# A change to a kernel

A Trainium2 kernel in raw Bass. Each change is traced through the code before it is run; then its result is given, and at the end why.

## The inputs

From the reference program:

~~~python
kernel_name = 'mk_flamingo_gated_d1_seqx_r8_c02e26'
~~~

The reference program's inputs, by name, type and shape:

~~~text
x: float32 [8, 128, 256]
ctx_2048: float32 [8, 128, 256]
mask_Bx1x2048_fk1: float32 [8, 1, 256]
g_xattn: float32 [1]
g_ffn: float32 [1]
L0_xattn_Wq: float32 [128, 128]
L0_xattn_bq: float32 [128]
L0_xattn_Wk: float32 [128, 128]
L0_xattn_bk: float32 [128]
L0_xattn_Wv: float32 [128, 128]
L0_xattn_bv: float32 [128]
L0_ffn_gate_w: float32 [64, 256]
L0_ffn_experts_w1: float32 [64, 176, 256]
L0_ffn_experts_w2: float32 [64, 256, 176]
L0_ffn_shared_gate_up: float32 [704, 256]
L0_ffn_shared_down: float32 [256, 352]
~~~

## The kernel

This version passes the check below. Parts that the changes do not touch are left out, as marked.

~~~python
import concourse.bass as bass
from concourse import mybir
from contextlib import ExitStack
def build_gated_block(nc, x, ctx_in, mask, g_xattn, g_ffn, wq, bq, wk, bk, wv, bv, gate, w_pair, w_main, w_tail, sgu, sd, out):
    F32, F32R, F16, U32, I32 = (mybir.dt.float32, mybir.dt.float32r, mybir.dt.float16, mybir.dt.uint32,
                                mybir.dt.int32)
    ALU, ACT, AX = mybir.AluOpType, mybir.ActivationFunctionType, mybir.AxisListType
    P = 128
    B, T = x.shape[1], x.shape[2]
    H, D = 16, 8
    TC = T // P
    E = gate.shape[2]
    K = 6
    OVER = 2
    TILES = E + OVER
    NT = B * P
    INNER, TAIL = 176, 48
    W1 = TC * INNER
    WE = W1 + T
    WP = 2 * WE + T
    WR = 16
    SC = sd.shape[1]
# ... lines 23 to 25 left out
    ROOT = float(D) ** 0.5
    HP = H // 2
    LANES = 8
    MASK_LANE = 4
    AROWS = P - 2
    RB = 4
# ... lines 32 to 38 stand in the diff
            return es.enter_context(nc.sbuf_tensor(name, shape, dt))
        def sem(name):
            return es.enter_context(nc.semaphore(name))
        q_parts = nc.dram_tensor("q_parts", [B, 2, P, T], F32).ap()
# ... lines 43 to 49 stand in the diff
        o_n = sb("o_n", [P, TC, P])
        w_sb = sb("w_sb", [P, 3, P])
# ... lines 52 to 60 left out
        ident = sb("ident", [P, P])
# ... lines 62 to 73 left out
        v8 = sb("v8", [P, B, 8])
        i8 = sb("i8", [P, B, 8], U32)
# ... lines 76 to 81 stand in the diff
        slot_f = sb("slot_f", [P, K])
# ... lines 83 to 96 stand in the diff
        extra = sb("extra", [E, 1])
        o_beg = sb("o_beg", [E, 1])
        o_end = sb("o_end", [E, 1])
        NOV = NT * K // (P + 1)
# ... lines 101 to 106 left out
        s_idx = sb("s_idx", [P, 8], U32)
        g_off = sb("g_off", [P, B + 1, E])
        sgu_sb = sb("sgu_sb", [P, TC, 2, SC, P])
        sd_sb = sb("sd_sb", [P, SC, T])
        with ExitStack() as attention:
# ... lines 112 to 115 left out
            for n in (2, 0, 1):
                for name, st, heads in (("q_st", q_st, H), ("k_st", k_st, HP)):
                    st[n] = attention.enter_context(nc.sbuf_tensor(f"{name}{n}", [P, heads, T], F32R))
            vals = attention.enter_context(nc.sbuf_tensor("vals", [P, B * TC, P], F32))
            v_pad = attention.enter_context(nc.sbuf_tensor("v_pad", [P, 2, TC, H, 32], F32))
# ... lines 121 to 127 stand in the diff
        rows = sb("rows", [P, RR, 2, RW])
        xe = sb("xe", [P, 2, 2 * TC, P])
# ... lines 130 to 136 stand in the diff
        s_gg = mask_bc[:, 1024:2048].rearrange("p (r n) -> p r n", r=2)
        def ps(name, banks):
            return es.enter_context(nc.psum_tensor(name, [P, 512 * banks], F32))
# ... lines 140 to 142 left out
        bank = [b0[:, :], b1[:, :], score[0][:, 0:512], score[0][:, 512:1024], score[1][:, 0:512],
                score[1][:, 512:1024], b6[:, :], b7[:, :]]
        ld_wk, ld_wq, ld_wv, ld_g, ld_small, ld_mask, ld_turn, ld_gate, ld_shared = [sem(n) for n in (
            "ld_wk", "ld_wq", "ld_wv", "ld_g", "ld_small", "ld_mask", "ld_turn", "ld_gate", "ld_shared")]
        ld_x, ld_ctx, ld_bc = [[sem(f"{n}{i}") for i in range(2)] for n in ("ld_x", "ld_ctx", "ld_bc")]
        ident_done, v_proj, lows_p = sem("ident_done"), sem("v_proj"), sem("lows_p")
        consts = sem("consts")
        zeroed = [sem(f"zeroed{n}") for n in range(3)]
        zero_col = sem("zero_col")
        dv = sem("dv")
        pl = sem("pl")
        pool_steps = sem("pool_steps")
        var_done, rstd_done, normed = sem("var_done"), sem("rstd_done"), sem("normed")
        proj = sem("proj")
# ... lines 157 to 164 left out
        a_done, max_done, b_done, exp_done, pv_done, os_done, t_ready, nm_done, v_ready, on_done, x1_done = [
            sem(n) for n in ("a_done", "max_done", "b_done", "exp_done", "pv_done", "os_done", "t_ready",
                             "nm_done", "v_ready", "on_done", "x1_done")]
        tanh_g = sem("tanh_g")
        z_row_done, slots_zeroed = sem("z_row_done"), sem("slots_zeroed")
        over_at, blank_done, patched, v_patched = [sem(n) for n in ("over_at", "blank_done", "patched", "v_patched")]
        sel_own, sel_least, v_own, v_least = [sem(n) for n in ("sel_own", "sel_least", "v_own", "v_least")]
        v_at = sem("v_at")
        var2_done, rstd2_done, top_done = [sem(n) for n in ("var2_done", "rstd2_done", "top_done")]
        tok_normed, xt_done = [sem(n) for n in ("tok_normed", "xt_done")]
        soft, softd, chosen_done, placed, dispatched, cnt_ready, lim_done, beg_in, beg_ready, plan_in, plan_ready, plan_done = [
            sem(n) for n in ("soft", "softd", "chosen_done", "placed", "dispatched", "cnt_ready", "lim_done", "beg_in",
                             "beg_ready", "plan_in", "plan_ready", "plan_done")]
        sg_ready, sth_done, sh_done, sdn_ready = [sem(n) for n in (
            "sg_ready", "sth_done", "sh_done", "sdn_ready")]
        acc_done = sem("acc_done")
        idx, xpose, xe_done, s1, th_done, hs_done, s2, y_done = [sem(n) for n in (
            "idx", "xpose", "xe_done", "s1", "th_done", "hs_done", "s2", "y_done")]
        w_in = [sem(f"w_in{n}") for n in range(WR)]
        rows_in = [sem(f"rows_in{n}") for n in range(RR)]
# ... lines 185 to 194 stand in the diff
        BACK = LAG + 27
        NP = NA // 2
# ... lines 197 to 219 left out
                events.setdefault(16 * b + place, []).append(("place", b, 0))
        STEPS = max(events) + 1
# ... lines 222 to 227 stand in the diff
        def low_done(j):
            return (lows, j + 1) if j < 2 else (lows_p, j - 1)
# ... lines 230 to 243 left out
        L_ROWS, L_LOAD, L_X, L_S1 = RR, WR - 1, 2, 1
        PAIRS = TILES // 2
        class Pair:
            def __init__(self, v):
                self.v = self.r = v
            def tile(self, i):
                return 2 * self.v + i
            def over(self):
                return self.v >= E // 2
            def use(self, ring):
                return self.v // ring
        def experts(eng, stages, over_values=None):
            for n in range(-max(L_ROWS, L_LOAD), PAIRS):
                if n == PAIRS - 1 - L_LOAD and over_values:
                    over_values()
                for lead, f in stages:
                    if 0 <= n + lead < PAIRS:
                        f(Pair(n + lead))
        def y_ring(e, i):
            return 2 * (e.r % 2) + i
        def y_bank(e, i):
            return bank[(5, 6, 1, 2)[2 * (e.r % 2) + i]][:, 0:T]
        def w_inner(slot, i, k, tail=False):
            at = i * WE + k * INNER + (P if tail else 0)
# ... lines 268 to 272 left out
        def up_bank(j):
            return 3 + 2 * (j % 2)
# ... lines 275 to 289 stand in the diff
            for k in range(K):
                last = eng.tensor_scalar(eq[:, k, :], iota_e[:, :], xn[:, b, T + k:T + k + 1], 1.0,
                                         ALU.is_equal, ALU.mult)
            link(last)
            link(eng.tensor_tensor(esum[:, :, :], eq[:, 0:3, :], eq[:, 3:6, :], ALU.add))
            link(eng.tensor_tensor(esum[:, 0, :], esum[:, 0, :], esum[:, 1, :], ALU.add))
            eng.tensor_tensor(chosen[:, b, :], esum[:, 0, :], esum[:, 2, :], ALU.add).then_inc(chosen_done, 1)
        flat_mask = mask.rearrange("(o b) t -> o (b t)", o=1)
        def q_lane(s, lane, u):
            heads = q_st[s][:, :, :].bitcast(F32).rearrange("p h t -> p (h t)")
            return heads[lane:P:LANES, u * HP * T:(u + 1) * HP * T]
# ... lines 301 to 320 left out
        def _(sp):
# ... lines 322 to 325 left out
            def load_masks(b):
                s, use = b % 3, stack_in[b % 3]
# ... lines 328 to 330 left out
                at = slice(MASK_LANE, MASK_LANE + 4 * LANES, LANES)
# ... lines 332 to 416 left out
            with sp.If(n_over > OVER):
                with sp.Fori(0, n_over - OVER) as i:
# ... lines 419 to 423 left out
                    sp.wait_ge(v_patched, 16 * i + 16)
                    sp.dma_start(rows[:, 0, 0, :], slots[bass.ds(e * CAP + c * P, P), :]).then_inc(v_rows, 16)
# ... lines 426 to 438 stand in the diff
            def link(ins):
                n[0] += 1
                ins.then_inc(pl, 1)
                pool.wait_ge(pl, n[0])
            def deviation(part, lo, hi):
                pool.wait_ge(var_done, part + 1)
# ... lines 445 to 456 left out
            pool.tensor_tensor(mask_hl[:, 2:4, :], twice, mask_hl[:, 0:2, :].bitcast(F32), ALU.subtract).then_inc(aug, 1)
            pool.tensor_tensor(mask_hl[:, 5:8:2, :], twice_k, mask_hl[:, 4:8:2, :].bitcast(F32), ALU.subtract).then_inc(aug, 1)
            pool.memset(k_st[1][:, :, :].bitcast(F32), 1.0).then_inc(zeroed[1], 1)
            link(pool.memset(ident[:], 0.0))
            link(pool.affine_select(out=ident[:], in_=ident[:], compare_op=ALU.not_equal, fill=1.0, base=0,
                                    pattern=[[-1, P]], channel_multiplier=1))
            pool.sem_inc(ident_done, 1)
            pool.memset(ones16[:], 1.0).then_inc(consts, 1)
            link(pool.memset(tri[:], 1.0))
            link(pool.affine_select(out=tri[:], in_=tri[:], compare_op=ALU.is_gt, fill=0.0, base=0,
                                    pattern=[[1, P]], channel_multiplier=-1))
            link(pool.memset(tri_f[:], 1.0))
            link(pool.affine_select(out=tri_f[:], in_=tri_f[:], compare_op=ALU.is_gt, fill=0.0, base=0,
                                    pattern=[[1, E]], channel_multiplier=-1))
            link(pool.memset(ones_f[:], 1.0))
            deviation(1, 2, B)
            link(pool.memset(v_pad[:, :, :, :, :], 0.0))
# ... lines 474 to 488 stand in the diff
            def lower(j):
                pool.wait_ge(highs, j + 1)
                if j >= RB:
                    pool.wait_ge(parts_out[j - RB], PARTS_OUT[j % 2])
                pool.tensor_tensor(low[:, j % RB, :], full[:, j % RB, :], high[:, j % RB, :].bitcast(F32), ALU.subtract).then_inc(lows_p, 1)
# ... lines 494 to 501 left out
            def dispatch(b):
# ... lines 503 to 505 left out
                for k in range(K):
                    pool.sem_inc(pool_steps, 1)
                    pool.indirect_dma_start(
                        out=slots, out_offset=bass.IndirectOffsetOnAxis(ap=slot_u[:, b, k:k + 1], axis=0),
                        in_=xn[:, b, :], in_offset=None, bounds_check=E * CAP - 1,
                        oob_is_err=False).then_inc(dispatched, 16)
# ... lines 512 to 521 left out
            for b in range(B):
# ... lines 523 to 525 left out
                pool.tensor_scalar(xn[:, b, 0:T], x_sb[:, b, :], mv[:, b, 0:1], rstd[:, b:b + 1],
                                   ALU.subtract, ALU.mult).then_inc(tok_normed, 1)
# ... lines 528 to 534 left out
            dispatch(B - 1)
            def scatter(e):
# ... lines 537 to 548 stand in the diff
                    out=slots, out_offset=bass.IndirectOffsetOnAxis(ap=g_idx[:, i:i + 1], axis=0),
                    in_=blank[:, :], in_offset=None, bounds_check=E * CAP - 1, oob_is_err=False).then_inc(done, 16)
# ... lines 551 to 559 left out
            for r in range(4):
                pool.wait_ge(y_out[r], 16 * ((TILES - r + 3) // 4))
            pool.sem_inc(v_free, 1)
            with pool.If(n_over > OVER):
                with pool.Fori(0, n_over - OVER) as i:
                    pool.wait_ge(v_at, i + 1)
                    patch(OVER, v_patched)
                    pool.wait_ge(v_idx, i + 1)
                    pool.sem_inc(pool_steps, 1)
# ... lines 569 to 577 stand in the diff
                pool.nop()
            pool.sem_inc(scattered, 1)
        @block.scalar
        def _(act):
# ... lines 582 to 584 left out
            act.dma_start(mask_bc[:, 0:2 * T], flat_mask[:, 0:2 * T].to_broadcast([P, 2 * T])).then_inc(ld_bc[0], 16)
            act.dma_start(mask_r[:, :], mask.rearrange("b (s p) -> (b s) p", p=P)).then_inc(ld_turn, 16)
            act.wait_ge(zero_col, 1)
            act.activation(q_st[1][:, :, :].rearrange("p h t -> p (h t)"),
                           zeros[:, :].to_broadcast([P, H * T]), ACT.Copy).then_inc(zeroed[1], 1)
            act.wait_ge(ld_ctx[0], 16)
            act.wait_ge(ld_wq, 16)
            act.dma_start(x_sb[:, 2:B, :], x[:, 2:B, :]).then_inc(ld_x[1], 16)
            def higher(j):
# ... lines 594 to 596 left out
                act.activation(high[:, j % RB, :], full[:, j % RB, :], ACT.Copy).then_inc(highs, 1)
# ... lines 598 to 603 left out
            act.dma_start(mask_bc[:, 2 * T:B * T], flat_mask[:, 2 * T:B * T].to_broadcast([P, (B - 2) * T])).then_inc(ld_bc[1], 16)
            act.dma_start(w_sb[:, 2, :], wv).then_inc(ld_wv, 16)
            act.dma_start(bv_sb[:, :], bv.to_broadcast([P, P])).then_inc(ld_wv, 16)
# ... lines 607 to 609 left out
            act.dma_start(g_sb[:, 0:1], g_xattn.to_broadcast([P, 1])).then_inc(ld_g, 16)
            act.dma_start(g_sb[:, 1:2], g_ffn.to_broadcast([P, 1])).then_inc(ld_g, 16)
# ... lines 612 to 617 left out
            def shared_tanh(j):
                act.wait_ge(sg_ready, j + 1)
                if j >= 2:
                    act.wait_ge(sh_done, j - 1)
                n_p = S_PART[j % SC]
# ... lines 623 to 629 stand in the diff
                                  z_row.rearrange("p (o w) -> p o w", o=1).to_broadcast([P, 4, RW])).then_inc(slots_zeroed, 16)
                if a == TANH_AT:
# ... lines 632 to 638 left out
                for kind, b, c in events.get(a - 1, []):
                    tb = bank[t_bank[(kind, b, c)]]
                    if kind == "max":
# ... lines 642 to 644 left out
                        act.activation(nm[:, b % 2, 0, :], tb[0:H, 0:T], ACT.Copy, scale=-1.0).then_inc(nm_done, 1)
                    if kind == "tokens":
                        act.wait_ge(t_ready, t_index[(kind, b, c)] + 1)
                        act.activation(xt[:, :, b * P:(b + 1) * P], tb[:, 0:TC * P].rearrange("p (k n) -> p k n", k=TC),
                                       ACT.Copy).then_inc(xt_done, 1)
                gq = group_of(a - 1)
                if gq is not None:
# ... lines 652 to 655 left out
                    act.activation(o_sb[:, b % 2, g, :], bank[6][:, 0:T], ACT.Copy).then_inc(os_done, 1)
                p = pair_of(a)
                if p is not None:
                    act.wait_ge(b_done, p + 1)
                    if p >= 4:
# ... lines 661 to 668 stand in the diff
                    act.wait_ge(s1, e.v - 1)
                act.activation(xe[:, e.r % 2, :, :], bank[7 * (e.r % 2)].rearrange("p (k n) -> p k n", n=P),
                               ACT.Copy).then_inc(xe_done, 1)
            def tanh(e):
                act.wait_ge(s1, e.v + 1)
                if not first(e, 2):
# ... lines 675 to 691 stand in the diff
                act.wait_ge(y_out[r], 16 * ((TILES - r + 3) // 4))
            with act.If(n_over > OVER):
                with act.Fori(0, n_over - OVER) as i:
                    act.wait_ge(v_x, i + 1)
                    act.activation(xe[:, 0, 0:TC, :], bank[0][:, 0:TC * P].rearrange("p (k n) -> p k n", k=TC),
                                   ACT.Copy).then_inc(v_xe, 1)
                    act.wait_ge(v_s1, i + 1)
                    act.activation(th[:, 0, 0:P], bank[3][:, 0:P], ACT.Tanh, scale=0.5)
# ... lines 700 to 717 stand in the diff
            def link(ins):
                n[0] += 1
                ins.then_inc(dv, 1)
                dve.wait_ge(dv, n[0])
            def variances(lo, hi):
# ... lines 723 to 728 left out
                dve.tensor_scalar(var[:, lo:hi], mv[:, lo:hi, 1], EPS, None, ALU.add).then_inc(var_done, 1)
            def normalize(bs):
                for b in bs:
                    dve.tensor_scalar(xn[:, b, 0:T], x_sb[:, b, :], mv[:, b, 0:1], rstd[:, b:b + 1],
                                      ALU.subtract, ALU.mult).then_inc(normed, 1)
# ... lines 734 to 765 left out
            def shared_hidden(j):
                nb, c = divmod(j, SC)
                n_p = S_PART[c]
                g_ps, u_ps = bank[up_bank(j)][0:n_p, :], bank[up_bank(j) + 1][0:n_p, :]
                dve.wait_ge(sth_done, j + 1)
                link(dve.scalar_tensor_tensor(s_gg[0:n_p, j % 2, :], s_th[0:n_p, j % 2, :], 1.0, g_ps, ALU.add, ALU.mult))
# ... lines 772 to 778 stand in the diff
                    dve.wait_ge(slots_zeroed, 16 * (E // 4))
                link(dve.tensor_tensor(prod[:, :, :], eq[:, :, :],
                                       tb[:, 0:E].rearrange("p (o e) -> p o e", o=1).to_broadcast([P, K, E]), ALU.mult))
                link(dve.tensor_reduce(slot_f[:, :], prod[:, :, :], AX.X, ALU.add))
                dve.scalar_tensor_tensor(slot_u[:, b, 0:K], xn[:, b, T:T + K], float(CAP), slot_f[:, :],
                                         ALU.mult, ALU.add).then_inc(placed, 1)
            for a in range(STEPS + 2):
# ... lines 786 to 791 left out
                for kind, b, c in events.get(a - 1, []):
# ... lines 793 to 796 left out
                    if kind == "max":
                        dve.wait_ge(nm_done, 2 * b + 1)
                        dve.scalar_tensor_tensor(nm[:, b % 2, 1, :], tb[0:H, 0:T], -1.0, nm[:, b % 2, 0, :].bitcast(F32),
                                                 ALU.mult, ALU.subtract).then_inc(nm_done, 1)
                    elif kind == "out":
                        src = tb.rearrange("p (h r) -> p h r", r=32)
                        link(dve.reciprocal(rz[:, :], src[:, :, D]))
                        dve.scalar_tensor_tensor(o_n[:, c, :].rearrange("p (h d) -> p h d", d=D), src[:, :, 0:D],
                                                 mask_c[:, b * TC + c:b * TC + c + 1],
                                                 rz[:, :].rearrange("p (h o) -> p h o", o=1).to_broadcast([P, H, D]),
                                                 ALU.mult, ALU.mult).then_inc(on_done, 1)
# ... lines 808 to 812 left out
                        take_projection(b, tb)
                    elif kind == "router":
# ... lines 815 to 822 stand in the diff
                        dve.scalar_tensor_tensor(x_sb[:, b, :], tb[:, 0:T], tg[:, 0:1], x_sb[:, b, :],
                                                 ALU.mult, ALU.add).then_inc(x1_done, 1)
                if a < NA:
# ... lines 826 to 829 left out
                    dve.tensor_reduce(mx[:, b % 2, :, h % 2 * HP + h // 2], bank[a_bank[a]].rearrange("p (c s) -> p c s", c=TC),
                                      AX.X, ALU.max).then_inc(max_done, 1)
                b, phase = divmod(a - BACK - 1, 16)
                if phase == 0 and 0 <= b < B:
                    dve.wait_ge(x1_done, b + 1)
                    link(dve.bn_stats(stats[:, b, :], x_sb[:, b, :]))
                    link(dve.bn_aggr(mv[:, b, :], stats[:, b, :]))
# ... lines 837 to 843 stand in the diff
            shared_hidden(0)
            shared_hidden(1)
# ... lines 846 to 860 stand in the diff
                link(dve.tensor_scalar(c_tmp[:, :], c128[:, :], n_e[:, 0:1], None, ALU.is_lt))
                dve.tensor_reduce(extra[:, :], c_tmp[:, :], AX.X, ALU.add).then_inc(beg_in, 1)
            def spans(_):
# ... lines 864 to 869 left out
                dve.tensor_tensor(t_c2[:, :], t_c[:, :], t_in[:, :], ALU.mult).then_inc(plan_in, 1)
            def take_plan(_):
                dve.wait_ge(plan_ready, 1)
                src = bank[2][0:1, 16:16 + 2 * NOV + 1]
                dve.tensor_copy(plan[0:1, 0:NOV], src[:, 0:NOV])
                dve.tensor_scalar(plan[0:1, NOV:2 * NOV], src[:, NOV:2 * NOV], float(B), None, ALU.add)
                dve.tensor_copy(plan[0:1, 2 * NOV:2 * NOV + 1], src[:, 2 * NOV:2 * NOV + 1]).then_inc(plan_done, 1)
# ... lines 877 to 893 left out
            def load_plan():
                for i in range(OVER):
                    e = dve.value_load(plan[0:1, i:i + 1], min_val=0, max_val=E - 1)
# ... lines 897 to 911 stand in the diff
                for i in range(2):
                    if not first(e, 4):
                        dve.wait_ge(y_out[y_ring(e, i)], 16 * (e.use(2) - 1))
                    select(r, i, expert_of(e, i, over_e), over_lim[i] if e.over() else e.tile(i), (2 * e.r + i) % 8,
                           e.tile(i) + 1, sel_own, sel_least, idx)
# ... lines 917 to 919 left out
            def hidden(e):
# ... lines 921 to 923 left out
                t, h, to = th[:, e.r % 2, :], bank[3 + e.r % 2], hs[:, e.r % 2, :]
                dve.scalar_tensor_tensor(to[:, 0:2 * P], t[:, 0:2 * P], 1.0, h[:, 0:2 * P], ALU.add, ALU.mult)
                for i in range(2):
                    part = slice(64 * i, 64 * i + 64)
# ... lines 928 to 932 left out
            for r in range(4):
                dve.wait_ge(y_out[r], 16 * ((TILES - r + 3) // 4))
            with dve.If(n_over > OVER):
                with dve.Fori(0, n_over - OVER) as i:
# ... lines 937 to 941 left out
                    select(0, 0, e, c * E + e, 0, i + 1, v_own, v_least, v_idx)
                    dve.wait_ge(v_th, i + 1)
                    dve.scalar_tensor_tensor(hs[:, 0, 0:P], th[:, 0, 0:P], 1.0, bank[3][:, 0:P], ALU.add, ALU.mult)
                    dve.scalar_tensor_tensor(hs[0:64, 0, 2 * P:3 * P], th[0:64, 0, 2 * P:3 * P], 1.0,
                                             bank[3][0:64, 2 * P:3 * P], ALU.add, ALU.mult).then_inc(v_hs, 1)
# ... lines 947 to 965 stand in the diff
            tr = nc.tensor.transpose
            def t_taken(kind, b, c):
# ... lines 968 to 970 left out
            def project(j, tb):
# ... lines 972 to 974 left out
                src = (ctx_sb if k_side else xn)[:, c:c + 2, 0:T]
# ... lines 976 to 994 left out
            def ring_drained():
                for use in ring_uses[-3:]:
                    pe.wait_ge(*ring_freed(*use))
            def shared_up(j):
# ... lines 999 to 1006 left out
                for half in range(2):
                    for k in range(TC):
                        last = mm(bank[up_bank(j) + half][0:S_PART[c], :], sgu_sb[:, k, half, c, 0:S_PART[c]],
                                  xt[:, k, nb * 512:(nb + 1) * 512], start=(k == 0), stop=(k == TC - 1))
                last.then_inc(sg_ready, 1)
# ... lines 1012 to 1022 stand in the diff
                    last = mm(tb[:, 0:E], (tri if b2 == b else ones16)[:, :], chosen[:, b2, :],
                              start=(b2 == 0), stop=(b2 == b))
# ... lines 1025 to 1139 left out
            def transpose_rows(e):
# ... lines 1141 to 1144 left out
                for i in range(2):
                    for k in range(TC):
                        at = (i * TC + k) * P
# ... lines 1148 to 1165 left out
            def second_product(e):
                slot = e.r % WR
                pe.wait_ge(hs_done, e.v + 1)
                if first(e, 1):
                    pe.wait_ge(sh_done, 2 * SC)
                elif first(e, 2):
                    pe.wait_ge(plan_done, 1)
                else:
                    pe.wait_ge(y_done, e.tile(0) - 2)
                for i in range(2):
                    mm(y_bank(e, i), hs[:, e.r % 2, i * P:(i + 1) * P], w_outer(slot, i), start=True, stop=False)
                    mm(y_bank(e, i), hs[:, e.r % 2, (2 + i) * P:(3 + i) * P], w_outer(slot, i, True),
                       start=False, stop=True).then_inc(s2, 1)
# ... lines 1179 to 1187 stand in the diff
            with pe.If(n_over > OVER):
                with pe.Fori(0, n_over - OVER) as i:
                    pe.wait_ge(v_rows, 16 * i + 16)
                    for k in range(TC):
                        last = tr(bank[0][:, k * P:(k + 1) * P], rows[:, 0, 0, k * P:(k + 1) * P], ident[:, :])
# ... lines 1193 to 1202 left out
                    pe.wait_ge(v_free, i + 1)
                    mm(bank[5][:, 0:T], hs[:, 0, 2 * P:3 * P], w_outer(0, 0, True), start=True, stop=False)
# ... lines 1205 to 1217 stand in the diff
    from concourse.bass_utils import run_bass_kernel_spmd as run
    P, H, D, TAIL = 128, 16, 8, 48
    a = {k: np.asarray(v) for k, v in inputs.items()}
    by_width = np.arange(H * D).reshape(H // 2, 2, D).transpose(2, 1, 0).reshape(-1)
    def pad(w, axis, size):
# ... lines 1223 to 1225 left out
    E, I, T = a["L0_ffn_experts_w1"].shape
# ... lines 1227 to 1254 left out
~~~

## The check

Each version is built for the chip and then run in the instruction-level simulator with its race detector on. The run must end, and the outputs must be finite and agree with the reference within bounds. A version can fail by a data race, a semaphore race, a deadlock, NaN or inf, wrong values, a read of memory that it has not written, or a refusal by the build. The simulator fills memory that was never written with NaN and refuses most reads of bytes that still belong to an earlier tile. The race detector takes semaphore waits and drains, with what follows from them, as order. Queue order serves between TensorE's matmuls and transposes, except in the row-tile case below; on another engine it does not order a compute instruction's write after an earlier compute instruction's read, whatever the distance. It also counts as data races, when nothing orders them, two engines on one PSUM bank and 32-partition quadrant, reads included; two matmuls from different row tiles of one tiling mode into one bank and quadrant; and two Pool instructions in which different Q7 cores both read or both write the same 16 partitions, the cores being counted from each operand's start partition. A wait on an engine's compute instruction covers its earlier compute instructions. Most reads of SBUF or PSUM bytes last written under another tensor's name are refused, padding included.

## Change 1, to the kernel above

~~~diff
--- before.py
+++ after.py
@@ -32,7 +32,9 @@
     FAR = 8192
     CAP = NT
     RR = 4
-    RW = T + 2 * K
+    RW = T + 2 * K + 1
+    SINK = NT
+    ACC = NT + P
     es = ExitStack()
     with es:
         def sb(name, shape, dt=F32):
@@ -43,7 +45,7 @@
         k_parts = nc.dram_tensor("k_parts", [B, 3, P, T], F32).ap()
         mask_rows = nc.dram_tensor("mask_rows", [B, 8, T], F32).ap()
         slots = nc.dram_tensor("slots", [E * CAP + P, RW], F32).ap()
-        routed = nc.dram_tensor("routed", [NT * K, T], F32).ap()
+        sums = [nc.dram_tensor(f"sums{n}", [ACC, T], F32).ap() for n in range(2)]
         x_sb = sb("x_sb", [P, B, T])
         ctx_sb = sb("ctx_sb", [P, B, T])
         xn = sb("xn", [P, B, RW])
@@ -76,6 +78,7 @@
         iota_e = sb("iota_e", [P, E])
         iota_p = sb("iota_p", [P, 1])
         iota_c = sb("iota_c", [P, B + 1])
+        sink = sb("sink", [P, 2])
         prod = sb("prod", [P, K, E])
         z_row = prod[:, :, :].rearrange("p k e -> p (k e)")[:, 0:RW]
         esum = sb("esum", [P, 3, E])
@@ -83,14 +86,14 @@
         slot_u = sb("slot_u", [P, B, 8], U32)
         g_idx = sb("g_idx", [P, OVER + 1], U32)
         t_sel = sb("t_sel", [P, 2, 8])
-        t_min = sb("t_min", [P, 2])
+        t_min = sb("t_min", [P, RR, 2])
+        e_w = sb("e_w", [P, RR, 2])
         tri = sb("tri", [P, P], F16)
         tri_f = sb("tri_f", [E, E])
         ones16 = sb("ones16", [P, P], F16)
         ones_f = sb("ones_f", [E, 1])
         e6 = sb("e6", [P, B, K])
         e6s = sb("e6s", [P, B])
-        ww = sb("ww", [P, B, K])
         n_e = sb("n_e", [E, 1])
         c128 = sb("c128", [E, 7])
         c_tmp = sb("c_tmp", [E, 7])
@@ -121,7 +124,7 @@
             probs = attention.enter_context(nc.sbuf_tensor("probs", [P, 4, 2 * TC * T], F32))
             o_sb = attention.enter_context(nc.sbuf_tensor("o_sb", [P, 2, 4, T], F32))
         with ExitStack() as late:
-            y6 = late.enter_context(nc.sbuf_tensor("y6", [P, B, K, T], F32))
+            y2 = late.enter_context(nc.sbuf_tensor("y2", [P, 2, B, T], F32))
         w_sb2 = sb("w_sb2", [P, WR, WP])
         s_h = sb("s_h", [P, SC, NT])
         s_th = sb("s_th", [P, 2, 512])
@@ -130,7 +133,7 @@
         th = sb("th", [P, 2, 3 * P])
         hs = sb("hs", [P, 2, 4 * P])
         y_sb = sb("y_sb", [P, 4, T])
-        lim = sb("lim", [P, B + 1, E])
+        lim = sb("lim", [P, 2, B + 1, E])
         blank = sb("blank", [P, RW])
         eq = mask_bc[:, 0:K * E].rearrange("p (k e) -> p k e", k=K)
         chosen = mask_bc[:, 512:512 + B * E // 2].bitcast(F16).rearrange("p (b e) -> p b e", b=B)
@@ -185,10 +188,11 @@
         y_out = [sem(f"y_out{n}") for n in range(4)]
         (v_w, v_idx, v_rows, v_x, v_xe, v_s1, v_th, v_hs, v_s2, v_y, v_out, v_free) = [
             sem(f"over_{n}") for n in ("w", "idx", "rows", "x", "xe", "s1", "th", "hs", "s2", "y", "out", "free")]
-        y6_in = [sem(f"y6_in{n}") for n in range(B)]
+        y2_in = [sem(f"y2_in{n}") for n in range(2)]
+        added = sem("added")
+        sums_zeroed, e_done = sem("sums_zeroed"), sem("e_done")
         scattered, stored = sem("scattered"), sem("stored")
-        mixed = [sem("mixed_dve"), sem("mixed_act")]
-        weights_done, weighted, summed = sem("weights_done"), sem("weighted"), sem("summed")
+        mixed = sem("mixed")
         block = es.enter_context(nc.Block())
         NA = B * H
         LAG = 24
@@ -222,6 +226,7 @@
         PARTS_OUT = (48, 32)
         STACK_IN = 16 * 10
         MAX_IN = 16 * 2
+        SUMS_ZEROED_AT = (88, 89)
         FULLS = 2
         values_at = {8 + 2 * n: n for n in range(4)}
         TANH_AT = 20
@@ -275,15 +280,12 @@
         def down_bank(b):
             number, half = {0: (1, 0), 2: (1, 1), 4: (2, 0), 6: (2, 1), 7: (4, 0), 1: (7, 0), 3: (6, 0), 5: (0, 0)}[b]
             return bank[number][:, half * T:half * T + T]
-        DOWN_ON_DVE = {0: 2, 2: 2, 4: 4, 6: 4, 7: 5}
+        DOWNS = {0: 2, 2: 2, 4: 4, 6: 4, 7: 5, 1: 6, 3: 7, 5: 8}
+        DOWNS_SOON = 6
         def expert_of(e, i, over):
             return over[i] if e.over() else e.tile(i)
         def first(e, n):
             return e.v < n
-        ON_PE = (1, 3, 5)
-        def mixed_by(b):
-            side = b in ON_PE
-            return mixed[side], sum((b2 in ON_PE) == side for b2 in range(b + 1))
         def ranks(eng, link, b):
             eng.wait_ge(top_done, b + 1)
             link(eng.tensor_copy(xn[:, b, T:T + K], i8[:, b, 0:K]))
@@ -426,13 +428,14 @@
             with sp.Else():
                 sp.nop()
             sp.wait_ge(scattered, 1)
-            for b in range(B):
-                src = routed[b * P * K:(b + 1) * P * K, :].rearrange("(p k) t -> p k t", k=K)
-                sp.dma_start(y6[:, b, :, :], src).then_inc(y6_in[b], 16)
-            for b in range(B):
-                sp.wait_ge(*mixed_by(b))
-                sp.dma_start(out[:, b, :], x_sb[:, b, :]).then_inc(stored, 16)
-            sp.wait_ge(stored, 16 * B)
+            for h in range(2):
+                for n in range(2):
+                    src = sums[n][0:NT, :].rearrange("(p b) t -> p b t", b=B)
+                    sp.dma_start(y2[:, n, 4 * h:4 * h + 4, :], src[:, 4 * h:4 * h + 4, :]).then_inc(y2_in[h], 16)
+            for h in range(2):
+                sp.wait_ge(mixed, 4 * h + 4)
+                sp.dma_start(out[:, 4 * h:4 * h + 4, :], x_sb[:, 4 * h:4 * h + 4, :]).then_inc(stored, 16)
+            sp.wait_ge(stored, 16 * 2)
         @block.gpsimd
         def _(pool):
             n = [0]
@@ -474,15 +477,17 @@
             link(pool.memset(v_pad[:, :, :, :, D:D + 1], 1.0))
             pool.iota(iota_e[:], pattern=[[1, E]], base=0, channel_multiplier=0, allow_small_or_imprecise_dtypes=True).then_inc(consts, 1)
             pool.iota(iota_c[:], pattern=[[P, B + 1]], base=0, channel_multiplier=1, allow_small_or_imprecise_dtypes=True).then_inc(consts, 1)
-            pool.iota(xn[:, :, T + K:RW], pattern=[[K * P, B], [1, K]], base=-FAR, channel_multiplier=K, allow_small_or_imprecise_dtypes=True).then_inc(consts, 1)
+            pool.iota(xn[:, :, T + 2 * K], pattern=[[1, B]], base=0, channel_multiplier=B, allow_small_or_imprecise_dtypes=True).then_inc(consts, 1)
             pool.iota(iota_p[:], pattern=[[0, 1]], base=0, channel_multiplier=1, allow_small_or_imprecise_dtypes=True).then_inc(consts, 1)
+            pool.iota(sink[:, 0:1], pattern=[[0, 1]], base=SINK, channel_multiplier=1, allow_small_or_imprecise_dtypes=True).then_inc(consts, 1)
+            pool.iota(sink[:, 1:2], pattern=[[0, 1]], base=-SINK, channel_multiplier=-1, allow_small_or_imprecise_dtypes=True).then_inc(consts, 1)
             pool.memset(t_sel[:], 0.0).then_inc(consts, 1)
             pool.memset(g_off[:, B, :], float(FAR * B))
             pool.iota(g_off[:, 0:B, :], pattern=[[P, B], [CAP, E]], base=0, channel_multiplier=1, allow_small_or_imprecise_dtypes=True).then_inc(consts, 1)
             pool.iota(c128[:], pattern=[[P, 7]], base=P, channel_multiplier=0, allow_small_or_imprecise_dtypes=True).then_inc(consts, 1)
             pool.iota(iota_q[:], pattern=[[1, NOV]], base=0, channel_multiplier=0, allow_small_or_imprecise_dtypes=True).then_inc(consts, 1)
             pool.memset(prod[:], 0.0).then_inc(z_row_done, 1)
-            pool.wait_ge(consts, 9)
+            pool.wait_ge(consts, 11)
             pool.sem_inc(consts, 1)
             pool.memset(q_st[2][:, :, :].bitcast(F32), 0.0).then_inc(zeroed[2], 1)
             pool.memset(k_st[2][:, :, :].bitcast(F32), 1.0).then_inc(zeroed[2], 1)
@@ -537,12 +542,16 @@
                 for i in range(2):
                     pool.wait_ge(idx, e.tile(i) + 1)
                     pool.wait_ge(y_done, e.tile(i) + 1)
+                    if first(e, 1):
+                        pool.wait_ge(sums_zeroed, 32)
+                    else:
+                        pool.wait_ge(y_out[y_ring(Pair(e.v - 1), i)], 16 * (Pair(e.v - 1).use(2) + 1))
                     pool.sem_inc(pool_steps, 1)
                     at = (2 * e.r + i) % 8
                     pool.indirect_dma_start(
-                        out=routed, out_offset=bass.IndirectOffsetOnAxis(ap=s_idx[:, at:at + 1], axis=0),
-                        in_=y_sb[:, y_ring(e, i), :], in_offset=None, bounds_check=NT * K - 1,
-                        oob_is_err=False).then_inc(y_out[y_ring(e, i)], 16)
+                        out=sums[i], out_offset=bass.IndirectOffsetOnAxis(ap=s_idx[:, at:at + 1], axis=0),
+                        in_=y_sb[:, y_ring(e, i), :], in_offset=None, bounds_check=ACC - 1,
+                        oob_is_err=True, compute_op=ALU.add).then_inc(y_out[y_ring(e, i)], 16)
             def patch(i, done):
                 pool.sem_inc(pool_steps, 1)
                 pool.indirect_dma_start(
@@ -569,9 +578,9 @@
                     pool.wait_ge(v_y, i + 1)
                     pool.sem_inc(pool_steps, 1)
                     pool.indirect_dma_start(
-                        out=routed, out_offset=bass.IndirectOffsetOnAxis(ap=s_idx[:, 0:1], axis=0),
-                        in_=y_sb[:, 0, :], in_offset=None, bounds_check=NT * K - 1,
-                        oob_is_err=False).then_inc(v_out, 16)
+                        out=sums[0], out_offset=bass.IndirectOffsetOnAxis(ap=s_idx[:, 0:1], axis=0),
+                        in_=y_sb[:, 0, :], in_offset=None, bounds_check=ACC - 1,
+                        oob_is_err=True, compute_op=ALU.add).then_inc(v_out, 16)
                     pool.wait_ge(v_out, 16 * i + 16)
                     pool.sem_inc(v_free, 1)
             with pool.Else():
@@ -623,7 +632,10 @@
                 act.activation(s_th[0:n_p, j % 2, :], bank[up_bank(j)][0:n_p, :], ACT.Tanh, scale=0.5).then_inc(sth_done, 1)
             heads = slots[0:E * CAP, :].rearrange("(e p) w -> p e w", p=CAP)[0:P]
             act.wait_ge(z_row_done, 1)
+            none = q_lane(0, 0, 1).rearrange("p (o w) -> p o w", o=1).to_broadcast([16, 9, HP * T])
             for a in range(STEPS + 2):
+                if a in SUMS_ZEROED_AT:
+                    act.dma_start(sums[a - SUMS_ZEROED_AT[0]].rearrange("(p n r) t -> p n (r t)", p=16, n=9), none).then_inc(sums_zeroed, 16)
                 if a in blanks_at:
                     n = 4 * blanks_at[a]
                     act.dma_start(heads[:, n:n + 4, :],
@@ -661,8 +673,8 @@
                         act.wait_ge(pv_done, (p - 4) // 2 + 1)
                     act.activation(probs[:, p % 4, 0:1024], score[p % 2][:, :], ACT.Exp, scale=1.0 / ROOT).then_inc(exp_done, 1)
             shared_tanh(0)
-            act.wait_ge(soft, 1)
-            act.activation(e6[:, :, :], e6[:, :, :], ACT.Exp).then_inc(softd, 1)
+            act.wait_ge(soft, B)
+            act.activation(e6[:, :, :], xn[:, :, T + K:T + 2 * K], ACT.Exp).then_inc(softd, 1)
             def take_x(e):
                 act.wait_ge(xpose, e.tile(0) + 2)
                 if not first(e, 2):
@@ -675,17 +687,18 @@
                     act.wait_ge(hs_done, e.v - 1)
                 act.activation(th[:, e.r % 2, :], bank[3 + e.r % 2][:, 0:3 * P], ACT.Tanh, scale=0.5).then_inc(th_done, 1)
             def take_y(e):
+                act.wait_ge(e_done, e.v + 1)
                 for i in range(2):
                     act.wait_ge(s2, e.tile(i) + 1)
                     if not first(e, 2):
                         act.wait_ge(y_out[y_ring(e, i)], 16 * e.use(2))
-                    act.activation(y_sb[:, y_ring(e, i), :], y_bank(e, i), ACT.Copy).then_inc(y_done, 1)
-            def take_sum(n):
-                act.wait_ge(summed, n + 1)
-                act.activation(x_sb[:, ON_PE[n], :], down_bank(ON_PE[n]), ACT.Copy).then_inc(mixed[1], 1)
+                    act.activation(y_sb[:, y_ring(e, i), :], y_bank(e, i), ACT.Copy, scale=e_w[:, e.r % RR, i:i + 1]).then_inc(y_done, 1)
+            def weigh(e):
+                act.wait_ge(sel_least, e.tile(1) + 1)
+                act.activation(e_w[:, e.r % RR, :], t_min[:, e.r % RR, :], ACT.Exp).then_inc(e_done, 1)
             for j in range(1, 2 * SC):
                 shared_tanh(j)
-            experts(act, [(L_X, take_x), (L_S1, tanh), (0, take_y)])
+            experts(act, [(L_X, take_x), (L_S1, tanh), (L_S1, weigh), (0, take_y)])
             act.wait_ge(plan_done, 1)
             n_over = act.value_load(plan[0:1, 2 * NOV:2 * NOV + 1], min_val=0, max_val=NOV)
             for r in range(4):
@@ -700,18 +713,12 @@
                     act.activation(th[0:64, 0, 2 * P:3 * P], bank[3][0:64, 2 * P:3 * P], ACT.Tanh, scale=0.5).then_inc(v_th, 1)
                     act.wait_ge(v_s2, i + 2)
                     act.wait_ge(v_free, i + 1)
-                    act.activation(y_sb[:, 0, :], bank[5][:, 0:T], ACT.Copy).then_inc(v_y, 1)
+                    act.wait_ge(v_least, i + 1)
+                    act.activation(e_w[:, 0, 0:1], t_min[:, 0, 0:1], ACT.Exp).then_inc(e_done, 1)
+                    act.wait_ge(e_done, i + (PAIRS + 1))
+                    act.activation(y_sb[:, 0, :], bank[5][:, 0:T], ACT.Copy, scale=e_w[:, 0, 0:1]).then_inc(v_y, 1)
             with act.Else():
                 act.nop()
-            act.wait_ge(weights_done, 1)
-            for n, b in enumerate(ON_PE):
-                act.wait_ge(y6_in[b], 16)
-                for k in range(K):
-                    last = act.activation(y6[:, b, k, :], y6[:, b, k, :], ACT.Copy, scale=ww[:, b, k:k + 1])
-                last.then_inc(weighted, 1)
-                if n:
-                    take_sum(n - 1)
-            take_sum(len(ON_PE) - 1)
         @block.vector
         def _(dve):
             n = [0]
@@ -772,7 +779,7 @@
                 dve.scalar_tensor_tensor(s_h[0:n_p, c, nb * 512:(nb + 1) * 512], s_gg[0:n_p, j % 2, :], tg[0:n_p, 2:3], u_ps,
                                          ALU.mult, ALU.mult).then_inc(sh_done, 1)
             def shared_add(b):
-                dve.wait_ge(sdn_ready, DOWN_ON_DVE[b])
+                dve.wait_ge(sdn_ready, DOWNS[b])
                 dve.tensor_tensor(x_sb[:, b, :], x_sb[:, b, :], down_bank(b), ALU.add).then_inc(acc_done, 1)
             def place(b, tb):
                 if b == 0:
@@ -815,8 +822,10 @@
                         lg = tb[:, 0:E]
                         link(dve.max(v8[:, b, :], lg))
                         dve.max_index(i8[:, b, :], v8[:, b, :], lg).then_inc(top_done, 1)
+                        dve.tensor_tensor(xn[:, b, T + K:T + 2 * K], v8[:, b, 0:K], v8[:, b, 0:1].to_broadcast([P, K]),
+                                          ALU.subtract).then_inc(soft, 1)
                         if b == RANKS_ON_POOL:
-                            dve.wait_ge(consts, 10)
+                            dve.wait_ge(consts, 12)
                         if RANKS_ON_POOL <= b < B - 2:
                             ranks(dve, link, b)
                     else:
@@ -837,7 +846,6 @@
                     dve.tensor_scalar(var[:, b:b + 1], mv[:, b, 1:2], EPS, None, ALU.add).then_inc(var2_done, 1)
                 if a == 16 * (B - 1) + BACK + 1:
                     ranks(dve, link, B - 2)
-            dve.tensor_tensor(e6[:, :, :], v8[:, :, 0:K], v8[:, :, 0:1].to_broadcast([P, B, K]), ALU.subtract).then_inc(soft, 1)
             ranks(dve, link, B - 1)
             dve.wait_ge(t_ready, len(t_index) + 1)
             place(B - 1, bank[7])
@@ -846,15 +854,15 @@
             dve.wait_ge(cnt_ready, 1)
             count = bank[7][:, E:2 * E].rearrange("p (o e) -> p o e", o=1).to_broadcast([P, B + 1, E])
             beyond = iota_c[:, :].rearrange("p (c o) -> p c o", o=1).to_broadcast([P, B + 1, E])
-            link(dve.scalar_tensor_tensor(lim[:, :, :], count, 0.0, beyond, ALU.add, ALU.is_gt))
-            link(dve.scalar_tensor_tensor(g_off[:, 0:B, :], lim[:, 0:B, :], float(FAR * B), g_off[:, 0:B, :], ALU.mult, ALU.add))
-            dve.tensor_scalar(lim[:, :, :], lim[:, :, :], -float(FAR), None, ALU.mult).then_inc(lim_done, 1)
+            link(dve.scalar_tensor_tensor(lim[:, 0], count, 0.0, beyond, ALU.add, ALU.is_gt))
+            dve.scalar_tensor_tensor(g_off[:, 0:B, :], lim[:, 0, 0:B, :], float(FAR * B), g_off[:, 0:B, :], ALU.mult, ALU.add)
+            link(dve.tensor_scalar(lim[:, 1], lim[:, 0], sink[:, 1:2], sink[:, 0:1], ALU.mult, ALU.add))
+            dve.sem_inc(lim_done, 1)
             def weights():
                 dve.wait_ge(softd, 1)
                 link(dve.tensor_reduce(e6s[:, :], e6[:, :, :], AX.X, ALU.add))
                 link(dve.reciprocal(e6s[:, :], e6s[:, :]))
                 link(dve.tensor_scalar(e6s[:, :], e6s[:, :], tg[:, 2:3], None, ALU.mult))
-                dve.tensor_tensor(ww[:, :, :], e6[:, :, :], e6s[:, :].rearrange("p (b o) -> p b o", o=1).to_broadcast([P, B, K]), ALU.mult).then_inc(weights_done, 1)
             def extra_tiles(_):
                 dve.wait_ge(cnt_ready, 1)
                 link(dve.tensor_copy(n_e[:, :], bank[2][0:E, 0:1]))
@@ -897,15 +905,15 @@
                     c = dve.value_load(plan[0:1, NOV + i:NOV + i + 1], min_val=0, max_val=B)
                     over_e.append(e)
                     over_lim.append(c * E + e)
-            lims = lim[:, :, :].rearrange("p c e -> p (c e)")
+            valid = lim[:, 0].rearrange("p c e -> p (c e)")
+            sunk = lim[:, 1].rearrange("p c e -> p (c e)")
             def select(r, i, e, at, to, count, own, least, done):
                 dve.scalar_tensor_tensor(t_sel[:, i, 0:K], rows[:, r, i, T:T + K], iota_e[:, bass.ds(e, 1)],
-                                         rows[:, r, i, T + K:RW], ALU.is_equal, ALU.mult).then_inc(own, 1)
+                                         rows[:, r, i, T + K:T + 2 * K], ALU.is_equal, ALU.mult).then_inc(own, 1)
+                dve.tensor_scalar(s_idx[:, to:to + 1], rows[:, r, i, T + 2 * K:RW], valid[:, bass.ds(at, 1)],
+                                  sunk[:, bass.ds(at, 1)], ALU.mult, ALU.add).then_inc(done, 1)
                 dve.wait_ge(own, count)
-                dve.tensor_reduce(t_min[:, i:i + 1], t_sel[:, i, 0:K + 1], AX.X, ALU.min).then_inc(least, 1)
-                dve.wait_ge(least, count)
-                dve.tensor_scalar(s_idx[:, to:to + 1], t_min[:, i:i + 1], lims[:, bass.ds(at, 1)], float(FAR),
-                                  ALU.max, ALU.add).then_inc(done, 1)
+                dve.tensor_reduce(t_min[:, r, i:i + 1], t_sel[:, i, 0:K], AX.X, ALU.min).then_inc(least, 1)
             def indices(e):
                 r = e.r % RR
                 dve.wait_ge(rows_in[r], 16 * (e.use(RR) + 1) + (16 if e.over() else 0))
@@ -947,19 +955,17 @@
             with dve.Else():
                 dve.nop()
             weights()
-            for b in DOWN_ON_DVE:
+            for b in DOWNS:
                 shared_add(b)
-            dve.wait_ge(weights_done, 1)
-            dve.wait_ge(acc_done, B - len(ON_PE))
-            for b in range(B):
-                if b not in ON_PE:
-                    dve.wait_ge(y6_in[b], 16)
-                    for k in range(K):
-                        ins = dve.scalar_tensor_tensor(x_sb[:, b, :], y6[:, b, k, :], ww[:, b, k:k + 1], x_sb[:, b, :],
-                                                       ALU.mult, ALU.add)
-                        if k < K - 1:
-                            link(ins)
-                    ins.then_inc(mixed[0], 1)
+            dve.wait_ge(acc_done, B)
+            for h in range(2):
+                part = slice(4 * h, 4 * h + 4)
+                dve.wait_ge(y2_in[h], 32)
+                dve.tensor_tensor(y2[:, 0, part, :], y2[:, 0, part, :], y2[:, 1, part, :], ALU.add).then_inc(added, 1)
+                dve.wait_ge(added, h + 1)
+                for b in range(4 * h, 4 * h + 4):
+                    dve.scalar_tensor_tensor(x_sb[:, b, :], y2[:, 0, b, :], e6s[:, b:b + 1], x_sb[:, b, :],
+                                             ALU.mult, ALU.add).then_inc(mixed, 1)
         @block.tensor
         def _(pe):
             mm = nc.tensor.matmul
@@ -1012,11 +1018,8 @@
             def shared_down(b):
                 for c in range(SC):
                     last = mm(down_bank(b), s_h[0:S_PART[c], c, b * P:(b + 1) * P], sd_sb[0:S_PART[c], c, :],
-                              start=(c == 0), stop=(c == SC - 1 and b not in ON_PE))
-                if b not in ON_PE:
-                    last.then_inc(sdn_ready, 1)
-                else:
-                    mm(down_bank(b), ident[:, :], x_sb[:, b, :], start=False, stop=False)
+                              start=(c == 0), stop=(c == SC - 1))
+                last.then_inc(sdn_ready, 1)
             def place(b, tb):
                 pe.wait_ge(chosen_done, b + 1)
                 for b2 in range(b + 1):
@@ -1179,9 +1182,8 @@
             experts(pe, [(L_X, transpose_rows), (L_S1, first_product), (0, second_product)])
             pe.wait_ge(plan_done, 1)
             pe.wait_ge(y_done, E)
-            for b in DOWN_ON_DVE:
+            for b in list(DOWNS)[:DOWNS_SOON]:
                 shared_down(b)
-            shared_down(ON_PE[0])
             n_over = pe.value_load(plan[0:1, 2 * NOV:2 * NOV + 1], min_val=0, max_val=NOV)
             pe.wait_ge(y_done, TILES)
             pe.sem_inc(v_s2, 1)
@@ -1205,13 +1207,8 @@
                     mm(bank[5][:, 0:T], hs[:, 0, 0:P], w_outer(0, 0), start=False, stop=True).then_inc(v_s2, 1)
             with pe.Else():
                 pe.nop()
-            for b in ON_PE[1:]:
+            for b in list(DOWNS)[DOWNS_SOON:]:
                 shared_down(b)
-            for n, b in enumerate(ON_PE):
-                pe.wait_ge(weighted, n + 1)
-                for k in range(K):
-                    last = mm(down_bank(b), ident[:, :], y6[:, b, k, :], start=False, stop=(k == K - 1))
-                last.then_inc(summed, 1)
 def kernel(**inputs):
     import numpy as np
     import concourse.bacc as bacc
~~~

### Trace

1. The hunks in order.
   - `RW` grows by one; `SINK`=NT and `ACC`=NT+P are new.
   - DRAM `routed` becomes `sums[0..1]`, [ACC, T].
   - SBUF gains `sink`, `e_w`, a ringed `t_min` and a two-plane `lim`. `ww` goes, and `y6` becomes `y2` in `late`.
   - Semaphores: `y2_in`, `added`, `sums_zeroed`, `e_done` and a single `mixed` arrive; `weights_done`, `weighted` and `summed` go.
   - `SUMS_ZEROED_AT`, `DOWNS` and `DOWNS_SOON` are new; `ON_PE` goes.
   - SP loads `y2` in two halves and stores in two halves.
   - Pool: new iotas, `consts` 11/12, and accumulating scatters into `sums[i]`.
   - ScalarE: two zeroing DMAs from a lane of `q_st[0]`, `weigh`, and a scaled `take_y`.
   - VectorE: logit differences go into `xn`; new limits, new `select` and a new final mix.
   - TensorE: the `ON_PE` sums go.

2. Sizes. `4 * h + 4` covers B=8, so NT=1024. `down_bank` puts two T halves in a 512-word bank, so T=256 fits with TC=2. ACC is 1152. `"(p n r) t -> p n (r t)"` with p=16, n=9 gives r=8, hence rows of 2048 words. `q_lane` returns [16, HP*T] = [16, 2048], broadcast 9 times. The shapes agree, and the source may repeat.

3. Are the counts on `consts` right? The increments are ones16, iota_e, iota_c, the xn column, iota_p, sink twice, t_sel, g_off, c128 and iota_q: 11. Pool waits 11 and adds one; VectorE waits 12. The counts agree.

4. Token ids: `pattern=[[1, B]], channel_multiplier=B` gives 8p+b. The read side `"(p b) t -> p b t"` maps row 8p+b to partition p, block b. For p=127, b=7 it is 1023, the last real row. The mapping closes.

5. Sink rows: the valid flag v is 1 or 0, and the sunk value is (1-v)(1024+p). The index is id·v plus that value. Valid rows give 0..1023; invalid rows give 1024..1151, all distinct within one DMA and inside `ACC - 1`. The Trainium skill demands unique destination indices within one accumulating DMA, and this meets it.

6. Accumulating scatters on one buffer must not overlap. Pair v waits `y_out[y_ring(Pair(v-1), i)]` for 16·((v-1)//2+1). For v=1 that is ring i at 16; for v=4, ring 2+i at 32. Each is the full count of the preceding scatter into `sums[i]`. The overflow loop follows waits on all four rings and its own `v_out`. Closed.

7. Weight values: the differences are at most 0, the matching entry is kept and the others become zero, so the minimum is the own difference. Its exp multiplies y, and `e6s` supplies the normaliser and gate. For b, the `xn` difference is written on VectorE before the `placed` increment that precedes its dispatch. `soft` reaches 8 before ScalarE reads all of them. The values are sound.

8. `t_sel` lost its wait on `least`. Is a rewrite ordered after the reduce? Reduce 0 precedes the product of tile 1, whose `own` count is waited; that covers reduce 0 before the next pair writes plane 0. Reduce 1 is covered by the next pair's first `own` wait. Closed. In the overflow loop ScalarE waits `v_least` before `v_y`, and Pool, SP and `v_rows` carry that onward.

9. `t_min` and `e_w` have four slots. At pair 4 VectorE waits `y_out` for 16·(2-1), the scatter of pair 0. That scatter waited for `y_done`, which follows `e_done` and the scaled copy. Slot 0 is free by then. The overflow wait `i + (PAIRS + 1)` equals PAIRS weighs plus i+1. Counts agree.

10. Limits: `g_off` is updated without its own link, but the next linked instruction covers it before `sem_inc(lim_done)`. In the final mix `added` reaches 1 and 2, and `mixed` reaches 4 and 8. `acc_done` reaches 8 from `DOWNS`. Bank 7, 6 and 0 halves follow waits `DOWNS` 6, 7, 8, matching issue order. These close.

11. Now the zeroing source. `none = q_lane(0, 0, 1)` is `q_st[0]`, partitions 0, 8, ..., 120, second half. ScalarE issues the reads at a=88 and a=89, completing on `sums_zeroed`. Who waits on it? Only `pool.wait_ge(sums_zeroed, 32)` in the first scatter, after `y_done`.

12. Are those source bytes reused before that? `q_st` belongs to `attention`, which is closed before `late` and `w_sb2`. `late` closes too, so `w_sb2` starts at the attention base. Its width is 16·1472·4 = 94208 bytes. If the stacks come first in that scope, set 2 takes 24576 bytes and `q_st[0]` spans 24576..40959. The half read is 32768..40959, which is `w_sb2` slots 5 and 6 (5888 bytes each). Lines 112 to 115 may shift this, yet only a shift above about 60 KiB escapes `w_sb2`.

13. When are slots 5 and 6 first written? Pairs 5 and 6 load before pair 0 is computed and so before any `y_done` or first scatter. The wait on `sums_zeroed` in Pool therefore comes after these loads and cannot order them. The load lines are left out but unchanged, and cannot name the new semaphore. A wait for attention batch 6 proves TensorE's reads. The Trainium skill's page on DMA bandwidth and descriptors states that DMAs are not ordered by queue and only the full completion count is order. The weight DMA write against the zeroing DMA's read has no ordering edge.

14. Is the lane zero as well? The stack-loading lines are left out. `q_lane` takes all 16 partitions of lane 0; whether this lane carries data for the second half cannot be settled here. If it did, batch 6's stack load would be a second unordered access and the values would be wrong. This stays open.

15. Weighing: the riskiest new access is the `none` read of aliased stack memory. Its completion is observed only long after the bytes are handed to expert weights. Index, count and accumulation checks all close. The forecast is a data race between the zeroing DMA's source read and the weight loads, tempered by the hidden load lines.

Verdict before the run: it fails with a data race (chance of passing: 40 in 100).

### Result

The version passed the check. It also gave the right result on a Trainium2 chip.

## Why change 1 passed

A near version failed with a data race:

~~~text
RaceCondition: Single-core race (core 0)
READ(e_w) without proper synchronization with prior op WRITE(e_w) which is Activation instruction #190, but this READ is only synchronized with Activation instructions through #189.
Prior Instruction I-1870 : ACT Activation wait:S[sel_least]>=2 out=[dt.float32@e_w_set:[[8, 128], [1, 2]]] in=[dt.float32@t_min_set:[[8, 128], [1, 2]], 0, 1, 0] func=ActivationFunctionType.Exp  update:S[e_done]++1
Current Instruction I-1879 : ACT Activation wait:S[s2]>=1 out=[dt.float32@y_sb_set:[[1024, 128], [1, 256]]] in=[dt.float32@score1_set+512:[[1024, 128], [1, 256]], 0, dt.float32@e_w_set:[[8, 128], [1, 1]], 0] func=ActivationFunctionType.Copy  update:S[y_done]++1
~~~

From that version to this one:

~~~diff
--- before.py
+++ after.py
@@ -688,4 +688,5 @@
                 act.activation(th[:, e.r % 2, :], bank[3 + e.r % 2][:, 0:3 * P], ACT.Tanh, scale=0.5).then_inc(th_done, 1)
             def take_y(e):
+                act.wait_ge(e_done, e.v + 1)
                 for i in range(2):
                     act.wait_ge(s2, e.tile(i) + 1)
~~~

The easiest place to break is `e_w`. ScalarE writes it in `weigh` and reads it back in `take_y` as the pointer operand `scale=e_w[:, e.r % RR, i:i + 1]`. `act.wait_ge(e_done, e.v + 1)` keeps this right. Pair 0's `weigh` raises `e_done` to 1 and `weigh` for pair 1 is issued before `take_y` for pair 0, so waiting for `e.v + 1` covers exactly the needed write.

The near version lacks only that line. Its message names write I-1870 (`sel_least>=2`, `e_done` incremented) and read I-1879 (`s2>=1`, an `e_w` scale), synchronized only through Activation #189 while the write is #190. These are pair 0's exp and its first scaled copy.

The deciding rule is in the message and in the Trainium skill's VectorE page: queue order does not make a same-engine read-after-write safe, and a ScalarE accumulator output used as the next `scale` was measured stale. That form is close but not identical; no chip run of this exact pair without the wait is shown. The overflow loop has its own line, `act.wait_ge(e_done, i + (PAIRS + 1))`.

Accumulation rests on the `y_out` wait for `Pair(e.v - 1)`, which gives each scatter of `scatter(e)` into `sums[i]` after pair 0's its predecessor's full count; pair 0's scatters wait for `sums_zeroed` at 32 instead.

The trace in hindsight. Step 13 went wrong. It says "The weight DMA write against the zeroing DMA's read has no ordering edge", though it saw neither the loads nor their waits. That the loads "cannot name the new semaphore" rules out only a direct wait. Step 12's overlap was likewise conditional on an assumed base. The passing version has no reported fault there, and the right chip result agrees. The printed lines do not show what orders or separates the bytes, so the suspicion should have stayed open, as step 14 left its question.

Step 9 used `e_done` only as a count and as part of slot reuse. It never asked whether ScalarE may read `e_w` straight after writing it, which is the new risk. The printed `weigh`, `take_y` and the first line of `take_y` answer it. Step 15 therefore ranked the wrong access as riskiest.

The recounts in steps 3, 6, 8 and 10 hold.

To carry over. When a change makes ScalarE compute a per-partition scale that ScalarE itself then reads, check for a wait that covers that very write, such as one on the producer's semaphore with the count of that very pair, or for an explicit drain between the two. An address overlap whose other side has unseen waits is an open question, not a missing edge.
